# A change to a kernel

A Trainium2 kernel in raw Bass. Each change is traced through the code before it is run; then its result is given, and at the end why.

## The inputs

From the reference program:

~~~python
kernel_name = 'mk_gps_d1_gnn_r8_3b8bc5'
~~~

The reference program's inputs, by name, type and shape:

~~~text
x: float32 [1250, 512]
src: int32 [20000]
dst: int32 [20000]
edge_type_2: int32 [20000]
L0_gnn_basis1: float32 [30, 512, 512]
L0_gnn_att1: float32 [2, 30]
L0_gnn_gate_w1: float32 [2, 512, 1]
L0_gnn_root1: float32 [512, 512]
L0_gnn_bias1: float32 [512]
L0_gnn_basis2: float32 [30, 512, 512]
L0_gnn_att2: float32 [2, 30]
L0_gnn_gate_w2: float32 [2, 512, 1]
L0_gnn_root2: float32 [512, 512]
L0_gnn_bias2: float32 [512]
L0_mix_ln1_g: float32 [2, 512]
L0_mix_ln1_b: float32 [2, 512]
L0_mix_ln2_g: float32 [2, 512]
L0_mix_ln2_b: float32 [2, 512]
L0_mix_Wq: float32 [2, 512, 512]
L0_mix_bq: float32 [2, 512]
L0_mix_Wk: float32 [2, 512, 512]
L0_mix_bk: float32 [2, 512]
L0_mix_Wv: float32 [2, 512, 512]
L0_mix_bv: float32 [2, 512]
L0_mix_Wo: float32 [2, 512, 512]
L0_mix_bo: float32 [2, 512]
L0_mix_proj: float32 [2, 256, 64]
L0_mix_W1: float32 [2, 512, 2048]
L0_mix_b1: float32 [2, 2048]
L0_mix_W2: float32 [2, 2048, 512]
L0_mix_b2: float32 [2, 512]
L0_ffn_Wq: float32 [512, 1024]
L0_ffn_bq: float32 [1024]
L0_ffn_keys: float32 [8, 2, 256, 64]
L0_ffn_w_down: float32 [65536, 512]
L0_ffn_w_up: float32 [65536, 512]
~~~

## The kernel

This version passes the check below. Parts that the changes do not touch are left out, as marked.

~~~python
from contextlib import ExitStack
import concourse.bass as bass
from concourse import mybir
F32 = mybir.dt.float32
I32 = mybir.dt.int32
U32 = mybir.dt.uint32
ALU = mybir.AluOpType
ACT = mybir.ActivationFunctionType
AX = mybir.AxisListType.X
ds = bass.ds
NODES, DIM, EDGES = 1250, 512, 20000
P = 125
TILES = NODES // P
PAIRS = TILES // 2
PT = 2 * P
KC = DIM // 128
BASES, RELS = 30, 2
HEADS, HD, FEATS = 8, 64, 256
HID = 4 * DIM
HC = HID // 128
HH = HC // 2
GROUPS = EDGES // P
CELLS = RELS * NODES * NODES
COLT = RELS * TILES
NORM = HD ** -0.25
EPS_K = 1e-4
EPS_LN = 1e-5
PKH, NKEYS, TOPK, HALF = 8, 256, 8, 64
SLOTS = PKH * TOPK
RING = 16
ROUNDS = SLOTS // RING
DRING = 8
HOLD = 8
MAGIC = float(0x5F3759DF)
def build(nc, a, out):
    with ExitStack() as ctx:
        def sb(name, shape, dt=F32):
            return ctx.enter_context(nc.sbuf_tensor(name, shape, dt))
        def sem(name):
            return ctx.enter_context(nc.semaphore(name))
        def dram(name, shape, dt=F32):
            return nc.dram_tensor(name, shape, dt, kind="Internal").ap()
        adj = dram("adj", [CELLS + 128, 1])
        cells_t = dram("cells_t", [GROUPS, P])
        xn_d = dram("xn_d", [NODES, DIM])
        res_d = dram("res_d", [NODES, DIM])
        adj_zero = adj[0:CELLS, :].rearrange("(z p f w) o -> z p f (w o)", z=5, p=P, f=4)
        adj_2d = adj[0:CELLS, :].rearrange("(k r) o -> k (r o)", r=NODES)
        def tok(ap):
            return ap.rearrange("(t p) d -> p t d", p=P)
        h = sb("h", [P, TILES, DIM])
        ident = sb("ident", [128, 128])
        ones = sb("ones", [HEADS, P])
        zeros = sb("zeros", [128, 128])
        headsel = sb("headsel", [128, KC, HEADS])
        att_b = sb("att_b", [128, 2, RELS * BASES])
        wreg = sb("wreg", [128, 4, 4 * DIM])
        projbd = sb("projbd", [128, 2 * FEATS])
        biasb = sb("biasb", [P, 2, DIM])
        cols = sb("cols", [128, 64])
        big = sb("big", [128, 20480])
        qv = sb("qv", [128, 10200])
        stage = sb("stage", [128, 5120])
        ctx_flat = sb("ctx_flat", [128, 2 * HEADS * (HD + 1)])
        ctx_sb = ctx_flat[:, :].rearrange("p (u d) -> p u d", u=2 * HEADS)
        st6 = sb("st6", [P, TILES, 6])
        mv = sb("mv", [P, TILES, 2])
        rs = sb("rs", [P, 4, TILES])
        small = sb("small", [P, 408])
        psum = [ctx.enter_context(nc.psum_tensor(f"bank{i}", [128, 512], F32)) for i in range(8)]
        def view(region, at, shape, parts=128):
            n = 1
            for s in shape:
                n *= s
            v = region[0:parts, at:at + n]
            if len(shape) == 2:
                v = v.rearrange("p (a b) -> p a b", a=shape[0])
            if len(shape) == 3:
                v = v.rearrange("p (a b c) -> p a b c", a=shape[0], b=shape[1])
            return v
# ... lines 81 to 118 left out
        slabs = [region[0:P, 0:5000].rearrange("p (s c r) -> p s c r", s=2, c=COLT) for region in (wflat, qv)]
# ... lines 120 to 160 left out
        s_const = sem("constants_made")
        s_edge = sem("edges_loaded")
        s_cell = sem("cells_step")
        s_cellp = sem("cells_transposed")
        s_cellsb = sem("cells_t_copied")
        s_cellw = sem("cells_t_written")
        s_cellb = sem("cells_broadcast")
        s_code = sem("edge_code_made")
        s_idx = sem("edge_index_made")
        s_adjz = sem("adjacency_zeroed")
        s_stg = sem("group_index_staged")
        s_adj = sem("group_added")
        s_ln = sem("ln0_step")
        s_xnw = sem("xn_written")
        s_att = sem("att_loaded")
        block = ctx.enter_context(nc.Block())
        cellb = big[0:P, :].rearrange("p (c w) -> p c w", c=PAIRS)
        CHUNK = GROUPS // PAIRS
        e_raw = qv[0:P, 5000:5480].bitcast(I32).rearrange("p (s g) -> p s g", s=3)
        e_f = view(qv, 5480, [3, GROUPS], P)
        cell_ts = view(qv, 5960, [2, P])
        cell, code, flag, trash = (view(ctx_flat, 256 + GROUPS * n, [GROUPS], P) for n in range(4))
        wmask = view(ctx_flat, 256 + 4 * GROUPS, [P], P)
        zbuf = wflat[0:P, 6144:6144 + CELLS // (20 * P)]
        e_idx = sb("e_idx", [P, GROUPS], I32)
        e_cnt = sb("e_cnt", [P, GROUPS])
        g_idx = sb("g_idx", [P, 1], I32)
        g_cnt = sb("g_cnt", [P, 1])
        tick = sb("tick", [1, 12 + 2 + 4 * SLOTS // HOLD])
        holds = [0, 0]
        def hold_dve():
            holds[0] = (holds[0] + 1) % 12
            nc.vector.memset(tick[:, holds[0]:holds[0] + 1], 0.0)
        def hold_pool():
            holds[1] += 1
            return nc.gpsimd.tensor_tensor(tick[:, 11 + holds[1]:12 + holds[1]], ones[0:1, 0:1], ones[0:1, 0:1], ALU.add)
        def rsqrt(dve, s, n, src, c0, w, row=0):
            v, y, t = (rs[:, k, c0:c0 + w] for k in (1, row, 2))
            yi, vi = y.bitcast(I32), v.bitcast(I32)
            nc.vector.tensor_scalar(v, src, EPS_LN, None, ALU.add).then_inc(s, 1)
            dve.wait_ge(s, n + 1)
            nc.vector.tensor_scalar(yi, vi, -0.5, MAGIC, ALU.mult, ALU.add).then_inc(s, 1)
            n += 2
            for _ in range(4):
                dve.wait_ge(s, n)
                nc.vector.tensor_tensor(t, y, y, ALU.mult).then_inc(s, 1)
                dve.wait_ge(s, n + 1)
                nc.vector.tensor_tensor(t, t, v, ALU.mult).then_inc(s, 1)
                dve.wait_ge(s, n + 2)
                nc.vector.tensor_scalar(t, t, -0.5, 1.5, ALU.mult, ALU.add).then_inc(s, 1)
                dve.wait_ge(s, n + 3)
                nc.vector.tensor_tensor(y, y, t, ALU.mult).then_inc(s, 1)
                n += 4
            return n
        RSQ = 18
        LN0_DONE = 3 * TILES + RSQ
        def setup_pool():
# ... lines 218 to 222 left out
            nc.gpsimd.memset(zbuf, 0.0).then_inc(s_const, 1)
            nc.gpsimd.iota(trash.bitcast(I32), pattern=[[0, GROUPS]], base=CELLS, channel_multiplier=1).then_inc(s_const, 1)
            nc.gpsimd.wait_ge(s_const, 7)
            nc.gpsimd.affine_select(out=ident[:, :], in_=ident[:, :], compare_op=ALU.not_equal, fill=1.0, base=0,
# ... lines 227 to 233 left out
        CONSTS = 9 + 2 * KC
        def adjacency_pool(pool):
            pool.wait_ge(s_idx, 4)
            pool.wait_ge(s_adjz, 5 * 16)
            def add_group(g):
                nc.gpsimd.tensor_copy(g_idx[:, :], e_idx[:, ds(g, 1)]).then_inc(s_stg, 1)
                nc.gpsimd.tensor_copy(g_cnt[:, :], e_cnt[:, ds(g, 1)]).then_inc(s_stg, 1)
                pool.wait_ge(s_stg, g * 2 + 2)
                hold_pool()
                nc.gpsimd.indirect_dma_start(
                    out=adj, out_offset=bass.IndirectOffsetOnAxis(ap=g_idx[:, :], axis=0), in_=g_cnt[:, :],
                    in_offset=None, bounds_check=CELLS + 127, oob_is_err=True, compute_op=ALU.add).then_inc(s_adj, 16)
            add_group(0)
            with pool.Fori(1, GROUPS) as g:
                pool.wait_ge(s_adj, g * 16)
                add_group(g)
        def setup_sp(sp):
# ... lines 251 to 255 left out
            attn_loads_sp(sp, 0)
            sp.wait_ge(s_cellsb, 2)
            sp.dma_start(cells_t[0:128, :], cell_ts[:, 0, :]).then_inc(s_cellw, 16)
            sp.dma_start(cells_t[128:GROUPS, :], cell_ts[0:GROUPS - 128, 1, :]).then_inc(s_cellw, 16)
            sp.wait_ge(s_cellw, 32)
            sp.dma_start(cellb[:, :, 0:CHUNK * P], cells_t.rearrange("g p -> (g p)").partition_broadcast(P).rearrange("q (c w) -> q c w", c=PAIRS)).then_inc(s_cellb, 16)
            sp.wait_ge(s_ln, LN0_DONE)
            sp.dma_start(tok(xn_d), h[:, :, :]).then_inc(s_xnw, 16)
            sp.wait_ge(s_const, 7)
            for n in range(5):
                sp.dma_start(adj_zero[n], zbuf.unsqueeze(1).to_broadcast([P, 4, CELLS // (20 * P)])).then_inc(s_adjz, 16)
            sp.wait_ge(s_adjz, 5 * 16)
            wo_load_sp(sp, 0)
        def setup_dve(dve):
            dve.wait_ge(s_edge, 48)
            nc.vector.tensor_copy(e_f, e_raw).then_inc(s_cell, 1)
            dve.wait_ge(s_cell, 1)
            nc.vector.tensor_scalar(e_f[:, 2, :], e_f[:, 2, :], 0.0, float(NODES), ALU.not_equal, ALU.mult).then_inc(s_cell, 1)
            dve.wait_ge(s_cell, 2)
            nc.vector.tensor_tensor(e_f[:, 2, :], e_f[:, 2, :], e_f[:, 1, :], ALU.add).then_inc(s_cell, 1)
            dve.wait_ge(s_cell, 3)
            nc.vector.scalar_tensor_tensor(cell, e_f[:, 2, :], float(NODES), e_f[:, 0, :], ALU.mult, ALU.add).then_inc(s_cell, 1)
            dve.wait_ge(s_cellp, 1)
            nc.vector.tensor_copy(cell_ts[:, 0, :], psum[0][:, 0:P]).then_inc(s_cellsb, 1)
            nc.vector.tensor_copy(cell_ts[0:GROUPS - 128, 1, :], psum[0][0:GROUPS - 128, 128:128 + P]).then_inc(s_cellsb, 1)
            dve.wait_ge(s_xin, 16)
            for t in range(TILES):
                nc.vector.bn_stats(st6[:, t, :], h[:, t, :]).then_inc(s_ln, 1)
            dve.wait_ge(s_ln, TILES)
            for t in range(TILES):
                nc.vector.bn_aggr(mv[:, t, :], st6[:, t, :]).then_inc(s_ln, 1)
            dve.wait_ge(s_ln, 2 * TILES)
            rsqrt(dve, s_ln, 2 * TILES, mv[:, :, 1], 0, TILES)
            dve.wait_ge(s_ln, 2 * TILES + RSQ)
            for t in range(TILES):
                nc.vector.tensor_scalar(h[:, t, :], h[:, t, :], mv[:, t, 0:1], rs[:, 0, t:t + 1], ALU.subtract, ALU.mult).then_inc(s_ln, 1)
        def merge_dve(dve, i, first, count):
            dve.wait_ge(s_cellb, 16)
            for n in range(first, first + count):
                part = big[0:P, ds(i * 4096 + P * n, P)]
                nc.vector.scalar_tensor_tensor(part, part, cell[:, ds(i * CHUNK + n, 1)], wmask,
                                               ALU.is_equal, ALU.mult, accum_out=code[:, ds(i * CHUNK + n, 1)]).then_inc(s_code, 1)
        def edge_index_dve(dve):
            dve.wait_ge(s_code, GROUPS)
            nc.vector.tensor_copy(e_cnt[:, :], code).then_inc(s_idx, 1)
            nc.vector.tensor_scalar(flag, code, 256.0, None, ALU.is_ge).then_inc(s_cell, 1)
            nc.vector.tensor_copy(trash, trash.bitcast(I32)).then_inc(s_cell, 1)
            dve.wait_ge(s_cell, 6)
            nc.vector.tensor_tensor(trash, trash, cell, ALU.subtract).then_inc(s_idx, 1)
            dve.wait_ge(s_idx, 2)
            nc.vector.tensor_tensor(trash, trash, flag, ALU.mult).then_inc(s_idx, 1)
            dve.wait_ge(s_idx, 3)
            nc.vector.tensor_tensor(e_idx[:, :], trash, cell, ALU.add).then_inc(s_idx, 1)
        def setup_pe(pe):
            pe.wait_ge(s_const, CONSTS)
            pe.wait_ge(s_cell, 4)
            nc.tensor.transpose(psum[0][:, 0:P], cell[:, 0:128], ident[0:P, 0:P])
            nc.tensor.transpose(psum[0][0:GROUPS - 128, 128:128 + P], cell[:, 128:GROUPS], ident[0:P, 0:P]).then_inc(s_cellp, 1)
        ADDS = dict(w=13 * 16, pj=32, pjT=1, pjS=4, v1=1, stat=2 * TILES + RSQ, z=TILES, yT_pe=KC * PAIRS, yT=KC * PAIRS, q_pe=KC * PAIRS,
                    sq=2 * KC * PAIRS, k=KC * PAIRS, k_pe=KC * PAIRS, v_pe=TILES, v=TILES, dg_pe=PAIRS, dg=PAIRS,
                    kd_pe=4 * TILES, kmx=4 * TILES, kd=4 * TILES, gmx=5, gmx_pe=2, ksub=TILES, kx=TILES, kf=TILES, ctx_pe=TILES, cT=4, cT_pe=1, ctx=4,
                    qs=PAIRS, qd_pe=4 * TILES, qm=4 * TILES, qn=4 * TILES, qx=4 * TILES, qT_pe=4 * TILES, qT=4 * TILES, o_pe=TILES,
                    rd=2 * TILES, o=2 * TILES, oT_pe=TILES, oT=TILES, at_pe=TILES, hat=2 * TILES, mw=48, ln2=2 * TILES + RSQ,
                    z2=TILES, y2_pe=KC * PAIRS, y2=KC * PAIRS, f1_pe=HC * PAIRS, f1=HC * PAIRS, f2_pe=TILES, hf=2 * TILES)
        m = {name: sem("mix_" + name) for name in ADDS}
        s_comb = sem("bases_added")
        s_comb0 = sem("relation_sums_zeroed")
        s_basis = [sem(f"basis_ring_{n}") for n in range(4)]
        proj_st = ctx_flat[:, 0:256].rearrange("p (k d) -> p k d", k=2)
        W_LOADS = 12 * 16
        BLOCKS = 2 * BASES // PAIRS
        BRING = 4
        def sq1(ap):
            return ap.rearrange("p a b -> p (a b)")
        def wo_load_sp(sp, l):
            sp.wait_ge(m["w"], l * ADDS["w"] + W_LOADS)
            sp.dma_start(wreg[:, 3, :].rearrange("p (k n) -> p k n", k=KC), a["L0_mix_Wo"][l].rearrange("(k p) n -> p k n", p=128)).then_inc(m["w"], 16)
        def attn_loads_sp(sp, l):
            for n, name in enumerate(("Wq", "Wk", "Wv")):
                sp.dma_start(wreg[:, n, :].rearrange("p (k n) -> p k n", k=KC),
                             a["L0_mix_" + name][l].rearrange("(k p) n -> p k n", p=128)).then_inc(m["w"], 16)
            for c, name in ((c_g1, "ln1_g"), (c_b1, "ln1_b"), (c_g2, "ln2_g"), (c_b2, "ln2_b"), (c_bq, "bq"), (c_bk, "bk"), (c_h1, "b1")):
                sp.dma_start(c, a["L0_mix_" + name][l].rearrange("(k p) -> p k", p=128), allow_slow_non_contiguous=True).then_inc(m["w"], 16)
            for b, name in ((b_v, "bv"), (b_o, "bo")):
                sp.dma_start(b, a["L0_mix_" + name][l].partition_broadcast(P)).then_inc(m["w"], 16)
            for s in range(2):
                sp.dma_start(proj_st[:, :, 64 * s:64 * s + 64], a["L0_mix_proj"][l].rearrange("(k p) d -> p k d", p=128)).then_inc(m["pj"], 16)
        def mlp_loads_sp(sp, l):
            sp.wait_ge(m["ctx"], l * ADDS["ctx"] + 4)
            sp.dma_start(w1_sb, a["L0_mix_W1"][l].rearrange("(k p) n -> p k n", p=128)).then_inc(m["mw"], 16)
            sp.dma_start(w2_sb, a["L0_mix_W2"][l].rearrange("(k p) n -> p k n", p=128)).then_inc(m["mw"], 16)
            sp.dma_start(b_2, a["L0_mix_b2"][l].partition_broadcast(P)).then_inc(m["mw"], 16)
        def bases_sp(sp, l=0):
            sp.wait_ge(m["hat"], 2 + 2 * TILES)
            sp.sem_inc(s_comb, 2 * BRING)
            with sp.Fori(0, PAIRS) as i:
                for n in range(BLOCKS):
                    gl, b = n // (BLOCKS // 2), n % (BLOCKS // 2)
                    sp.wait_ge(s_comb, i * (2 * BLOCKS) + 2 * n + 2)
                    sp.dma_start(wreg[:, n % BRING, :].rearrange("p (k n) -> p k n", k=KC),
                                 a[f"L0_gnn_basis{gl + 1}"][ds(i * (BLOCKS // 2) + b, 1), :, :].rearrange("o (k p) n -> p (o k) n", p=128)
                                 ).then_inc(s_basis[n % BRING], 16)
        KD_BANKS = (6, 7, 4, 5)
        def ln1_dve(dve, l):
            n = l * ADDS["stat"]
            for t in range(TILES):
                nc.vector.bn_stats(st6[:, t, :], h[:, t, :]).then_inc(m["stat"], 1)
            dve.wait_ge(m["stat"], n + TILES)
            for t in range(TILES):
                nc.vector.bn_aggr(mv[:, t, :], st6[:, t, :]).then_inc(m["stat"], 1)
            dve.wait_ge(m["stat"], n + 2 * TILES)
            n = rsqrt(dve, m["stat"], n + 2 * TILES, mv[:, :, 1], 0, TILES)
            dve.wait_ge(m["stat"], n)
        def subtract_k(dve, l, t):
            kt = kdash[:, ds(t, 1), :].rearrange("p o (h m) -> p (o h) m", h=HEADS)
            nc.vector.tensor_tensor(kt, kt, sq1(kshift[:, ds(t, 1), :]).unsqueeze(2).to_broadcast([P, HEADS, FEATS]), ALU.subtract).then_inc(m["ksub"], 1)
        def attn1_dve(dve, l):
            dve.wait_ge(m["pjT"], l * ADDS["pjT"] + 1)
            for s in range(2):
                rows = slice(64 * s, 64 * s + 64)
                nc.vector.memset(projbd[rows, FEATS * (1 - s):FEATS * (2 - s)], 0.0).then_inc(m["pjS"], 1)
                nc.vector.tensor_scalar(projbd[rows, FEATS * s:FEATS * s + FEATS], psum[7][rows, 0:FEATS], NORM, None,
                                        ALU.mult).then_inc(m["pjS"], 1)
            if l == 1:
                dve.wait_ge(g_sem[1]["z"], 4 + 2 * TILES)
# ... lines 381 to 391 left out
            def norm1(i):
                dve.wait_ge(m["yT_pe"], l * ADDS["yT_pe"] + i * KC + KC)
                for j in range(2):
                    nc.vector.tensor_scalar(zst[:, j, :], sq1(h[:, ds(i * 2 + j, 1), :]), mv[:, ds(i * 2 + j, 1), 0:1].rearrange("p a b -> p (a b)"),
                                            rs[:, 0, ds(i * 2 + j, 1)], ALU.subtract, ALU.mult).then_inc(m["z"], 1)
            def pair(i, last):
                for c in range(KC):
                    dve.wait_ge(m["k_pe"], l * ADDS["k_pe"] + i * KC + c + 1)
                    nc.vector.tensor_scalar(k_t[:, c, :], psum[4 + c % 2][:, 0:PT], c_bk[:, c:c + 1], None, ALU.add).then_inc(m["k"], 1)
                    if l == 0:
                        merge_dve(dve, i, c * CHUNK // KC, CHUNK // KC)
                for j in range(2):
                    dve.wait_ge(m["v_pe"], l * ADDS["v_pe"] + i * 2 + j + 1)
                    nc.vector.tensor_tensor(v_aug[:, ds(i * 2 + j, 1), :, 0:HD].rearrange("p o h d -> p (o h) d"),
                                            psum[6 + j][0:P, :].rearrange("p (h d) -> p h d", h=HEADS),
                                            b_v.rearrange("p (h d) -> p h d", h=HEADS), ALU.add).then_inc(m["v"], 1)
                if not last:
                    norm1(i + 1)
                dve.wait_ge(m["dg_pe"], l * ADDS["dg_pe"] + i + 1)
                nc.vector.tensor_scalar(diag[:, ds(i * 2, 2), :, :].rearrange("p t s h -> p (t s h)"), psum[0][0:P, 0:32],
                                        0.5 * NORM * NORM, None, ALU.mult).then_inc(m["dg"], 1)
                for n in range(8):
                    j, c = n // 4, n % 4
# ... lines 415 to 425 left out
            dve.wait_ge(m["gmx"], l * ADDS["gmx"] + 2)
            nc.vector.tensor_scalar(kmax_d, ident[0:HEADS, 0:HEADS], kmax_t, None, ALU.mult).then_inc(m["gmx"], 1)
            dve.wait_ge(m["gmx_pe"], l * ADDS["gmx_pe"] + 2)
            nc.vector.tensor_copy(kmax_all, psum[1][0:P, 0:HEADS]).then_inc(m["gmx"], 1)
            dve.wait_ge(m["gmx"], l * ADDS["gmx"] + 4)
            dve.wait_ge(m["dg"], l * ADDS["dg"] + PAIRS)
            nc.vector.tensor_tensor(kshift, diag[:, :, 1, :], kmax_all.unsqueeze(1).to_broadcast([P, TILES, HEADS]), ALU.add).then_inc(m["gmx"], 1)
            dve.wait_ge(m["gmx"], l * ADDS["gmx"] + 5)
            dve.wait_ge(m["kd"], l * ADDS["kd"] + 4 + 4 * TILES)
# ... lines 435 to 454 left out
            def turn(i):
                pe.wait_ge(m["z"], l * ADDS["z"] + i * 2 + 2)
                pe.wait_ge(m["dg"], l * ADDS["dg"] + i + 1)
                for c in range(KC):
                    for j in range(2):
                        mm = nc.tensor.transpose(psum[c // 2][:, 256 * (c % 2) + P * j:256 * (c % 2) + P * j + P],
                                                 zst[:, j, 128 * c:128 * c + 128], ident[0:P, 0:P])
                    mm.then_inc(m["yT_pe"], 1)
# ... lines 463 to 508 left out
        def attn1_act(act, l):
            act.wait_ge(m["w"], l * ADDS["w"] + W_LOADS)
            def scale(i):
                for c in range(KC):
                    act.wait_ge(m["yT_pe"], l * ADDS["yT_pe"] + i * KC + 2 * (c // 2) + 2 + KC)
                    nc.scalar.activation(y_t[:, c, :], psum[c // 2][:, 256 * (c % 2):256 * (c % 2) + PT], ACT.Identity,
                                         bias=c_b1[:, c:c + 1], scale=c_g1[:, c:c + 1]).then_inc(m["yT"], 1)
            def pair(i, last):
                for c in range(KC):
                    act.wait_ge(m["q_pe"], l * ADDS["q_pe"] + i * KC + c + 1)
                    nc.scalar.activation(q_t[:, c, ds(i * PT, PT)], psum[2 + c % 2][:, 0:PT], ACT.Identity,
                                         bias=c_bq[:, c:c + 1])
                    nc.scalar.activation(sq[:, 0, c, :], psum[2 + c % 2][:, 0:PT], ACT.Square, bias=c_bq[:, c:c + 1]).then_inc(m["sq"], 1)
                    act.wait_ge(m["k"], l * ADDS["k"] + i * KC + c + 3)
                    nc.scalar.activation(sq[:, 1, c, :], k_t[:, c, :], ACT.Square).then_inc(m["sq"], 1)
# ... lines 524 to 534 left out
        def attn2_act(act, l):
            act.wait_ge(m["kd"], l * ADDS["kd"] + 4 + 4 * TILES)
            if l == 0:
                act.wait_ge(s_idx, 4)
                act.sem_inc(m["ctx_pe"], 2)
            with act.Fori(0, PAIRS) as i:
                for j in range(2):
                    act.wait_ge(m["ctx_pe"], l * ADDS["ctx_pe"] + i * 2 + j + 1)
                    nc.scalar.activation(v_st[:, j, :], v_aug[:, ds(i * 2 + j, 1), :, :].rearrange("p o h d -> p (o h d)"), ACT.Copy)
                    act.wait_ge(m["ksub"], l * ADDS["ksub"] + i * 2 + j + 1)
                    nc.scalar.activation(kfeat[:, j, :], sq1(kdash[:, ds(i * 2 + j, 1), :]), ACT.Exp).then_inc(m["kx"], 1)
        def attn2_dve(dve, l):
            def pair(i, last):
                for j in range(2):
                    dve.wait_ge(m["kx"], l * ADDS["kx"] + i * 2 + j + 1)
                    nc.vector.tensor_scalar(kfeat[:, j, :], kfeat[:, j, :], EPS_K, None, ALU.add).then_inc(m["kf"], 1)
                    if not last:
                        subtract_k(dve, l, i * 2 + (2 + j))
# ... lines 553 to 579 left out
        STEPS = 2 * KC
        QD_BANKS = (0, 1, 6, 7)
        def attn3_dve(dve, l):
            dve.wait_ge(m["ctx_pe"], l * ADDS["ctx_pe"] + 2 + TILES)
            nc.vector.tensor_copy(q_st, q_t[:, :, 0:PT]).then_inc(m["qs"], 1)
            def pair(i, last):
                def normalize(j):
                    dve.wait_ge(m["o_pe"], l * ADDS["o_pe"] + i * 2 + j + 1)
                    for b in range(2):
                        nc.vector.reciprocal(rden[:, j, 4 * b:4 * b + 4].unsqueeze(2),
                                             psum[4 + b][0:P, 0:4 * (HD + 1)].rearrange("p (h d) -> p h d", h=4)[:, :, HD:HD + 1]).then_inc(m["rd"], 1)
                    dve.wait_ge(m["rd"], l * ADDS["rd"] + i * 4 + 2 * j + 2)
                    for b in range(2):
                        nc.vector.tensor_tensor(o_sb[:, j, 256 * b:256 * b + 256].rearrange("p (h d) -> p h d", h=4),
                                                psum[4 + b][0:P, 0:4 * (HD + 1)].rearrange("p (h d) -> p h d", h=4)[:, :, 0:HD],
                                                rden[:, j, 4 * b:4 * b + 4].unsqueeze(2).to_broadcast([P, 4, HD]), ALU.mult).then_inc(m["o"], 1)
                def residual(j):
                    ht = sq1(h[:, ds(i * 2 + j, 1), :])
                    dve.wait_ge(m["at_pe"], l * ADDS["at_pe"] + i * 2 + j + 1)
                    nc.vector.tensor_tensor(ht, psum[3][0:P, :], ht, ALU.add).then_inc(m["hat"], 1)
                    dve.wait_ge(m["hat"], l * ADDS["hat"] + i * 4 + 2 * j + 3)
                    nc.vector.tensor_tensor(ht, ht, b_o, ALU.add).then_inc(m["hat"], 1)
                for n in range(STEPS + 2):
                    if n == 7:
                        normalize(0)
                    if n < STEPS:
# ... lines 606 to 609 left out
                        nc.vector.scalar_tensor_tensor(qneg[:, n % 4, :], qmax[:, n % 4, :], -1.0,
                                                       diag[:, ds(i * 2 + j, 1), 0, 2 * c:2 * c + 2].rearrange("p o s -> p (o s)"),
                                                       ALU.mult, ALU.subtract).then_inc(m["qn"], 1)
                    if n == STEPS - 1 and not last:
                        nc.vector.tensor_copy(q_st, q_t[:, :, ds(i * PT + PT, PT)]).then_inc(m["qs"], 1)
                    if n >= 2:
                        dve.wait_ge(m["qT_pe"], l * ADDS["qT_pe"] + i * STEPS + (n - 2) + 5)
                        nc.vector.tensor_scalar(qfeat_t[:, n % 2, :], psum[2 + n % 2][:, 0:4 * P], EPS_K, None, ALU.add).then_inc(m["qT"], 1)
                residual(0)
                normalize(1)
# ... lines 620 to 627 left out
                def turn(j):
                    act.wait_ge(m["oT_pe"], l * ADDS["oT_pe"] + i * 2 + j + 1)
                    nc.scalar.activation(o_t[:, j, :], psum[2][:, 0:4 * P], ACT.Copy).then_inc(m["oT"], 1)
# ... lines 631 to 654 left out
                def out_proj(j):
                    pe.wait_ge(m["o"], l * ADDS["o"] + i * 4 + 2 * j + 4)
                    pe.wait_ge(m["oT"], l * ADDS["oT"] + i * 2 + j + 1)
                    for k in range(KC):
                        mm = nc.tensor.transpose(psum[2][:, P * k:P * k + P], o_sb[:, j, 128 * k:128 * k + 128], ident[0:P, 0:P])
                    mm.then_inc(m["oT_pe"], 1)
                def out_mm(j):
                    pe.wait_ge(m["oT"], l * ADDS["oT"] + i * 2 + j + 2)
                    pe.wait_ge(m["hat"], l * ADDS["hat"] + i * 4 + 2 * j + 1)
                    for k in range(KC):
                        mm = nc.tensor.matmul(psum[3][0:P, :], o_t[:, j, P * k:P * k + P], wreg[:, 3, 512 * k:512 * k + 512],
                                              start=(k == 0), stop=(k == KC - 1))
                    mm.then_inc(m["at_pe"], 1)
# ... lines 668 to 701 left out
        def ln2_dve(dve, l):
            n = l * ADDS["ln2"]
            for t in range(TILES):
                nc.vector.bn_stats(st6[:, t, :], h[:, t, :]).then_inc(m["ln2"], 1)
            dve.wait_ge(m["ln2"], n + TILES)
            for t in range(TILES):
                nc.vector.bn_aggr(mv[:, t, :], st6[:, t, :]).then_inc(m["ln2"], 1)
            dve.wait_ge(m["ln2"], n + 2 * TILES)
            rsqrt(dve, m["ln2"], n + 2 * TILES, mv[:, :, 1], 0, TILES, row=3)
            dve.wait_ge(m["ln2"], n + LN2)
        def norm2(dve, l, i):
            dve.wait_ge(m["y2_pe"], l * ADDS["y2_pe"] + i * KC + KC)
            for j in range(2):
                nc.vector.tensor_scalar(zst[:, j, :], sq1(h[:, ds(i * 2 + j, 1), :]), sq1(mv[:, ds(i * 2 + j, 1), 0:1]), rs[:, 3, ds(i * 2 + j, 1)],
                                        ALU.subtract, ALU.mult).then_inc(m["z2"], 1)
        def ffn_take(dve, l, i):
            for j in range(2):
                ht = sq1(h[:, ds(i * 2 + j, 1), :])
                dve.wait_ge(m["f2_pe"], l * ADDS["f2_pe"] + i * 2 + j + 1)
                nc.vector.tensor_tensor(ht, psum[5 + j][0:P, :], ht, ALU.add).then_inc(m["hf"], 1)
                dve.wait_ge(m["hf"], l * ADDS["hf"] + i * 4 + 2 * j + 3)
                nc.vector.tensor_tensor(ht, ht, b_2, ALU.add).then_inc(m["hf"], 1)
        def mlp_dve(dve):
            dve.wait_ge(s_att, 32)
# ... lines 726 to 731 left out
            def combine(i, blocks):
                for n in blocks:
                    gl, b = n // (BLOCKS // 2), n % (BLOCKS // 2)
                    dve.wait_ge(s_basis[n % BRING], i * (16 * BLOCKS // BRING) + 16 * (n // BRING) + 16)
                    dve.wait_ge(s_comb, i * (2 * BLOCKS) + 2 * n + 2 * BRING)
                    for r in range(RELS):
                        nc.vector.scalar_tensor_tensor(wrel[:, gl, r, :], wreg[:, n % BRING, :], att_b[:, gl, ds(i * (BLOCKS // 2) + (r * BASES + b), 1)],
                                                       wrel[:, gl, r, :], ALU.mult, ALU.add).then_inc(s_comb, 1)
            with dve.Fori(0, PAIRS - 1) as i:
                combine(i, range(BLOCKS // 2))
# ... lines 742 to 747 left out
        def ffn_turn_pe(pe, l, i):
            pe.wait_ge(m["z2"], l * ADDS["z2"] + i * 2 + 2)
            for c in range(KC):
                for j in range(2):
                    mm = nc.tensor.transpose(psum[c // 2][:, 256 * (c % 2) + P * j:256 * (c % 2) + P * j + P],
                                             zst[:, j, 128 * c:128 * c + 128], ident[0:P, 0:P])
                mm.then_inc(m["y2_pe"], 1)
        def ffn_body_pe(pe, l, i, between=None):
            pe.wait_ge(m["y2"], l * ADDS["y2"] + i * KC + KC)
            for half in range(2):
# ... lines 758 to 775 left out
        def mlp_start_pe(pe, l):
            pe.wait_ge(m["mw"], l * ADDS["mw"] + 48)
            pe.wait_ge(m["hat"], l * ADDS["hat"] + 2 + 2 * TILES)
        def mlp_pe(pe):
            mlp_start_pe(pe, 0)
            pe.sem_inc(m["f1"], 4)
            pe.sem_inc(m["hf"], 2)
            ffn_turn_pe(pe, 0, 0)
            with pe.Fori(0, PAIRS - 1) as i:
                ffn_body_pe(pe, 0, i, between=lambda: ffn_turn_pe(pe, 0, i + 1))
            ffn_body_pe(pe, 0, PAIRS - 1)
        def ffn_scale_act(act, l, i):
            for c in range(KC):
                act.wait_ge(m["y2_pe"], l * ADDS["y2_pe"] + i * KC + 2 * (c // 2) + 2 + KC)
                nc.scalar.activation(y_t[:, c, :], psum[c // 2][:, 256 * (c % 2):256 * (c % 2) + PT], ACT.Identity,
                                     bias=c_b2[:, c:c + 1], scale=c_g2[:, c:c + 1]).then_inc(m["y2"], 1)
        def ffn_gelu_act(act, l, i):
            for n in range(HC):
                act.wait_ge(m["f1_pe"], l * ADDS["f1_pe"] + i * HC + n + 1)
                nc.scalar.activation(act_t[:, n % HH, :], psum[F1_BANKS[n % 4]][:, 0:PT], ACT.Gelu, bias=c_h1[:, n:n + 1]).then_inc(m["f1"], 1)
        def mlp_act(act):
            ffn_scale_act(act, 0, 0)
            with act.Fori(0, PAIRS - 1) as i:
                ffn_gelu_act(act, 0, i)
                ffn_scale_act(act, 0, i + 1)
            ffn_gelu_act(act, 0, PAIRS - 1)
        g_names = "w x xT_pe xT gt_pe gt z_pe z r agg out xin st".split()
        g_sem = [{n: sem(f"gcn{gl}_{n}") for n in g_names} for gl in range(2)]
        s_slab = [[sem(f"gcn{gl}_slab_{j}") for j in range(2)] for gl in range(2)]
        OUT_DONE = 4 + 2 * TILES
        COMB_DONE = 2 * BRING + 2 * 2 * BASES
        b_g = b_v
        xin = view(stage, 2024, [2, DIM], P)
        def gcn_sp(sp, gl):
            g = g_sem[gl]
            if gl == 0:
                sp.wait_ge(s_comb, COMB_DONE)
                sp.wait_ge(m["hf"], 2 + 2 * TILES)
                sp.wait_ge(s_xnw, 16)
            else:
                sp.wait_ge(g_sem[0]["r"], 2 + TILES)
            sp.dma_start(root_sb, a[f"L0_gnn_root{gl + 1}"].rearrange("(k p) n -> p k n", p=128)).then_inc(g["w"], 16)
            for r in range(RELS):
                sp.dma_start(c_gate[:, :, r], a[f"L0_gnn_gate_w{gl + 1}"][r].rearrange("(k p) o -> p (k o)", p=128), allow_slow_non_contiguous=True).then_inc(g["w"], 16)
            sp.dma_start(b_g, a[f"L0_gnn_bias{gl + 1}"].partition_broadcast(P)).then_inc(g["w"], 16)
            if gl == 0:
                with sp.Fori(0, PAIRS) as i:
                    sp.wait_ge(g["xT_pe"], i * 2 + 2)
                    sp.dma_start(gx, tok(xn_d)[:, ds(i * 2, 2), :]).then_inc(g["x"], 16)
            def load_slab(i, j):
                sp.dma_start(slabs[gl][:, j, :, :], adj_2d[:, ds(i * PT + j * P, P)].rearrange("(c p) r -> p c r", p=P)).then_inc(s_slab[gl][j], 16)
            if gl == 0:
                sp.wait_ge(s_adj, 16 * GROUPS)
                load_slab(0, 0)
                load_slab(0, 1)
            else:
                load_slab(0, 0)
                sp.wait_ge(g["r"], 2 + TILES)
                sp.wait_ge(g_sem[0]["agg"], 2 + TILES)
                load_slab(0, 1)
                attn_loads_sp(sp, 1)
            sp.sem_inc(g["agg"], 2)
            with sp.Fori(1, PAIRS) as i:
                for j in range(2):
                    sp.wait_ge(g["agg"], i * 2 + j + 1)
                    load_slab(i, j)
        def gcn_x_act(act, gl):
            g = g_sem[gl]
            with act.Fori(0, PAIRS) as i:
                act.wait_ge(g["out"], i * 4 + 4)
                act.dma_start(xin, tok(a["x"])[:, ds(i * 2, 2), :]).then_inc(g["xin"], 16)
                act.wait_ge(g["out"], i * 4 + 8)
                act.dma_start(tok(res_d)[:, ds(i * 2, 2), :], gx).then_inc(g["st"], 16)
        def gcn_pe(pe, gl):
# ... lines 850 to 860 left out
                    mm.then_inc(g["xT_pe"], 1)
                for j in range(2):
                    pe.wait_ge(g["xT"], i * 2 + j + 1)
                    for k in range(KC):
                        mm = nc.tensor.matmul(psum[j][0:P, 500:502], gx_t[:, j, P * k:P * k + P], c_gate[:, k, :], start=(k == 0), stop=(k == KC - 1))
                    mm.then_inc(g["gt_pe"], 1)
                    for r in range(RELS):
                        pe.wait_ge(g["z"], i * 4 + 2 * j + r + 1)
                        for k in range(KC):
                            mm = nc.tensor.matmul(psum[2 + 3 * j + r][0:P, :], gx_t[:, j, P * k:P * k + P], wrel[:, gl, r, 512 * k:512 * k + 512],
                                                  start=(k == 0), stop=(k == KC - 1))
                        mm.then_inc(g["z_pe"], 1)
                    pe.wait_ge(g["r"], i * 2 + j + 1)
                    for k in range(KC):
                        mm = nc.tensor.matmul(psum[4 + 3 * j][0:P, :], gx_t[:, j, P * k:P * k + P], root_sb[:, k, :], start=(k == 0), stop=(k == KC - 1))
                    mm.then_inc(g["z_pe"], 1)
            pe.wait_ge(g["z"], 4 + 2 * TILES)
            pe.wait_ge(g["gt"], 2 + TILES)
            pe.sem_inc(g["out"], 4)
            with pe.Fori(0, PAIRS) as i:
                for j in range(2):
                    pe.wait_ge(s_slab[gl][j], i * 16 + 16)
                    pe.wait_ge(g["out"], i * 4 + 2 * j + 1)
                    for c in range(COLT):
                        mm = nc.tensor.matmul(psum[j][0:P, :], slabs[gl][:, j, c, :], zrel[:, c, :], start=(c == 0), stop=(c == COLT - 1))
                    mm.then_inc(g["agg"], 1)
        def gcn_act(act, gl):
            g = g_sem[gl]
            act.sem_inc(g["gt"], 2)
            act.sem_inc(g["xT_pe"], 2)
            with act.Fori(0, PAIRS) as i:
                for j in range(2):
                    act.wait_ge(g["xT_pe"], i * 2 + j + 3)
                    nc.scalar.activation(gx_t[:, j, :], psum[j][:, 0:4 * P], ACT.Copy).then_inc(g["xT"], 1)
                for j in range(2):
                    act.wait_ge(g["gt_pe"], i * 2 + j + 1)
                    nc.scalar.activation(gate[:, j, :], psum[j][0:P, 500:502], ACT.Sigmoid).then_inc(g["gt"], 1)
                    act.wait_ge(g["gt"], i * 2 + j + 3)
                    for r in range(RELS):
                        act.wait_ge(g["z_pe"], i * 6 + 3 * j + r + 1)
                        nc.scalar.activation(sq1(zrel[:, ds(i * 2 + (j + r * TILES), 1), :]), psum[2 + 3 * j + r][0:P, :], ACT.Identity,
                                             scale=gate[:, j, r:r + 1]).then_inc(g["z"], 1)
        def gcn_dve(dve, gl):
# ... lines 904 to 908 left out
            with dve.Fori(0, PAIRS) as i:
# ... lines 910 to 912 left out
                for j in range(2):
                    dve.wait_ge(g["z_pe"], i * 6 + 3 * j + 3)
                    nc.vector.tensor_tensor(sq1(xroot[:, ds(i * 2 + j, 1), :]), psum[4 + 3 * j][0:P, :], b_g, ALU.add).then_inc(g["r"], 1)
            with dve.Fori(0, PAIRS) as i:
                if gl == 1:
                    dve.wait_ge(g["st"], i * 16 + 16)
                for j in range(2):
                    dve.wait_ge(g["agg"], i * 2 + j + 3)
                    t = i * 2 + j
                    dst = sq1(x1[:, ds(t, 1), :]) if gl == 0 else gx[:, j, :]
                    nc.vector.tensor_tensor(dst, psum[j][0:P, :], sq1(xroot[:, ds(t, 1), :]), ALU.add).then_inc(g["out"], 1)
                    dve.wait_ge(g["out"], i * 4 + 2 * j + 5)
                    if gl == 0:
                        nc.vector.tensor_scalar(dst, dst, 0.0, None, ALU.max).then_inc(g["out"], 1)
                    else:
                        dve.wait_ge(g["xin"], i * 16 + 16)
                        nc.vector.tensor_tensor(dst, dst, xin[:, j, :], ALU.add).then_inc(g["out"], 1)
        p_w, p_keys, p_keysT, p_keysS, p_res, p_h, p_ln, p_x, p_xT_pe, p_xT, p_q_pe, p_q, p_s_pe, p_top, p_exp, p_slots, p_vals, p_dn, p_up, p_diag, p_out = (
            sem("mem_" + n) for n in ("weights keys keysT_pe keys_placed residual_in h ln x xT_pe xT q_pe q s_pe top exp slots vals dots_done "
# ... lines 932 to 938 left out
        QB = 4
        EXP_AT = 48
        TAKE_AT = 40
        LN3 = 4 + RSQ
        def landed(t, j, n):
            return t * (16 * 2 * ROUNDS) + 16 * (j * 2 * ROUNDS + n // RING + 1)
# ... lines 945 to 955 left out
            def store(i, j):
                sp.wait_ge(p_out, i * 2 + (j + 2))
                sp.dma_start(tok(out)[:, ds(i * 2 + j, 1), :], acc_of[j].unsqueeze(1)).then_inc(s_out[j], 16)
# ... lines 959 to 994 left out
        def mem_pe(pe):
# ... lines 996 to 1007 left out
            def scores(t, j, hh):
                pe.wait_ge(p_q, t * PKH + (j * PKH + hh + 1))
                pe.wait_ge(p_top, t * TOPN + (j * TOPN + 4 * max(hh - 1, 0) + 16))
                nc.tensor.matmul(psum[3 + hh % 2][0:P, :], pq_t[:, hh, :], keybd[:, hh, :], start=True, stop=True).then_inc(p_s_pe, 1)
            def queries(b):
                for hh in range(QB * b, QB * b + QB):
                    for k in range(KC):
                        mm = nc.tensor.matmul(psum[1 + b][:, P * (hh % QB):P * (hh % QB) + P], wqf[:, k, 128 * hh:128 * hh + 128],
                                              xl_t[:, P * k:P * k + P], start=(k == 0), stop=(k == KC - 1), skip_group_check=True)
                mm.then_inc(p_q_pe, 1)
            def turn(t, j):
                pe.wait_ge(p_x, t + (j + 1))
                for k in range(KC):
                    mm = nc.tensor.transpose(psum[0][:, P * k:P * k + P], xl[:, j % 2, 128 * k:128 * k + 128], ident[0:P, 0:P])
                mm.then_inc(p_xT_pe, 1)
                pe.wait_ge(p_xT, t + (j + 1))
                queries(0)
                queries(1)
            def rows(t, j, first, n):
                if first == 0:
                    pe.wait_ge(p_out, t + (j + 1))
                for s in range(first, first + n):
                    pe.wait_ge(p_diag, t * SLOTS + (j * SLOTS + s + 2))
                    pe.wait_ge(s_row[s % RING], landed(t, j, SLOTS + s))
                    nc.tensor.matmul(psum[7][0:P, :], diags[:, s % DRING, :], ring[s % RING], start=(s == 0), stop=(s == SLOTS - 1),
                                     skip_group_check=True).then_inc(p_up, 1)
            def tile(t, j):
                scores(t, j + 1, 0)
                scores(t, j + 1, 1)
                for hh in range(2, PKH):
                    rows(t, j, 2 * hh - 4, 2)
                    scores(t, j + 1, hh)
                rows(t, j, 2 * PKH - 4, SLOTS - 2 * PKH + 4)
# ... lines 1041 to 1054 left out
        def mem_act(act):
            act.wait_ge(p_keysT, 1)
            act.wait_ge(p_w, 32)
            for s in range(2):
                for b in range(4):
                    rows = slice(64 * s, 64 * s + 64)
                    nc.scalar.activation(keybd[rows, 2 * b:2 * b + 2, NKEYS * s:NKEYS * s + NKEYS],
                                         psum[2 + b][rows, :].rearrange("p (h m) -> p h m", h=2), ACT.Copy).then_inc(p_keysS, 1)
            ffn_scale_act(act, 1, 0)
            ffn_gelu_act(act, 1, 0)
            def turn(t, j):
                act.wait_ge(p_xT_pe, t + (j + 1))
                nc.scalar.activation(xl_t, psum[0][:, 0:4 * P], ACT.Copy).then_inc(p_xT, 1)
                for hh in range(PKH):
                    b = hh // QB
                    if hh % QB == 0:
                        act.wait_ge(p_q_pe, t * 2 + (2 * j + b + 1))
                    nc.scalar.activation(pq_t[:, hh, :], psum[1 + b][:, P * (hh % QB):P * (hh % QB) + P], ACT.Identity,
                                         bias=c_bqf[:, hh:hh + 1]).then_inc(p_q, 1)
            def exps(t, j):
                act.wait_ge(p_exp, t * 2 + (2 * j + 1))
                nc.scalar.activation(probs.rearrange("p h k -> p (h k)"), probs.rearrange("p h k -> p (h k)"), ACT.Exp).then_inc(p_exp, 1)
            def place(t, j, first, n):
                if first == 0:
                    act.wait_ge(p_vals, t + (j + 1))
                for s in range(first, first + n):
                    act.wait_ge(p_up, t * SLOTS + (j * SLOTS + s - DRING + 1 + RING))
                    nc.scalar.activation(diags[:, s % DRING, :], ident[0:P, 0:P], ACT.Copy, scale=vals[:, s:s + 1]).then_inc(p_diag, 1)
            def tile(t, j):
                place(t, j, 0, EXP_AT)
                exps(t, j + 1)
                place(t, j, EXP_AT, SLOTS - EXP_AT)
# ... lines 1087 to 1100 left out
            def step(ins, sync=True):
                nonlocal n
                ins.then_inc(p_top, 1)
                n += 1
                if sync:
                    dve.wait_ge(p_top, t * TOPN + n)
                    hold_dve()
# ... lines 1108 to 1139 left out
        TOPN = 4 * PKH + 2 + 2 * PKH + 4 + 6 + 1 + 3
# ... lines 1141 to 1161 left out
            def norm3(t, j):
                nc.vector.tensor_scalar(xl[:, j, :], sq1(h[:, ds(t, 1), :]), mvm[:, j, 0:1], rs[:, 0, j:j + 1], ALU.subtract, ALU.mult).then_inc(p_x, 1)
            def dots(i, j, first=0, n=SLOTS):
                for s in range(first, first + n):
                    dve.wait_ge(s_row[s % RING], landed(i * 2, j, s))
                    nc.vector.tensor_tensor_reduce(out=ring[s % RING], in0=ring[s % RING], in1=xl[:, j, :], scale=1.0, scalar=0.0,
                                                   op0=ALU.mult, op1=ALU.add, accum_out=inner[:, s:s + 1]).then_inc(p_dn, 1)
            def weigh(i, j):
                dve.wait_ge(p_dn, i * (2 * SLOTS) + ((j + 1) * SLOTS))
                dve.wait_ge(p_diag, i * (2 * SLOTS) + (j * SLOTS + 1))
                nc.vector.scalar_tensor_tensor(vals, inner, 0.0, probs.rearrange("p h k -> p (h k)"), ALU.max, ALU.mult).then_inc(p_vals, 1)
            def take(i, j):
                dve.wait_ge(s_out[j], i * 16 + 16)
                dve.wait_ge(p_up, i * (2 * SLOTS) + (RING + (j + 1) * SLOTS))
                nc.vector.tensor_tensor(acc_of[j], psum[7][0:P, :], sq1(h[:, ds(i * 2 + j, 1), :]), ALU.add).then_inc(p_out, 1)
# ... lines 1177 to 1208 left out
        def _(sp):
            setup_sp(sp)
            mlp_loads_sp(sp, 0)
            bases_sp(sp)
            gcn_sp(sp, 0)
            gcn_sp(sp, 1)
            wo_load_sp(sp, 1)
            mlp_loads_sp(sp, 1)
            mem_sp(sp)
        @block.gpsimd
        def _(pool):
            setup_pool()
            adjacency_pool(pool)
            mem_pool(pool)
        @block.tensor
        def _(pe):
            setup_pe(pe)
            for l in range(2):
                attn1_pe(pe, l)
                attn2_pe(pe, l)
                attn3_pe(pe, l)
                if l == 0:
                    mlp_pe(pe)
                    gcn_pe(pe, 0)
                    gcn_pe(pe, 1)
            mem_pe(pe)
        @block.scalar
        def _(act):
            for l in range(2):
                attn1_act(act, l)
                attn2_act(act, l)
                attn3_act(act, l)
                if l == 0:
                    mlp_act(act)
                    gcn_act(act, 0)
                    gcn_act(act, 1)
                    gcn_x_act(act, 1)
            mem_act(act)
        @block.vector
        def _(dve):
            setup_dve(dve)
            for l in range(2):
                attn1_dve(dve, l)
                attn2_dve(dve, l)
                attn3_dve(dve, l)
                if l == 0:
                    mlp_dve(dve)
                    ln1_dve(dve, 1)
                    gcn_dve(dve, 0)
                    gcn_dve(dve, 1)
            mem_dve(dve)
def kernel(**inputs):
# ... lines 1261 to 1265 left out
    for name, value in inputs.items():
        v = np.ascontiguousarray(value)
        arrays["in_" + name] = v
        aps[name] = nc.dram_tensor("in_" + name, v.shape, mybir.dt.from_np(v.dtype), kind="ExternalInput").ap()
    out = nc.dram_tensor("out", (NODES, DIM), F32, kind="ExternalOutput").ap()
# ... lines 1271 to 1274 left out
~~~

## The check

Each version is built for the chip and then run in the instruction-level simulator with its race detector on. The run must end, and the outputs must be finite and agree with the reference within bounds. A version can fail by a data race, a semaphore race, a deadlock, NaN or inf, wrong values, a read of memory that it has not written, or a refusal by the build. The simulator fills memory that was never written with NaN and refuses most reads of bytes that still belong to an earlier tile.

## Change 1, to the kernel above

~~~diff
--- before.py
+++ after.py
@@ -45,7 +45,7 @@
         xn_d = dram("xn_d", [NODES, DIM])
         res_d = dram("res_d", [NODES, DIM])
         adj_zero = adj[0:CELLS, :].rearrange("(z p f w) o -> z p f (w o)", z=5, p=P, f=4)
-        adj_2d = adj[0:CELLS, :].rearrange("(k r) o -> k (r o)", r=NODES)
+        adj_t = adj[0:CELLS, :].rearrange("(t p n) o -> t p (n o)", p=P, n=COLT * P)
         def tok(ap):
             return ap.rearrange("(t p) d -> p t d", p=P)
         h = sb("h", [P, TILES, DIM])
@@ -179,6 +179,7 @@
         e_raw = qv[0:P, 5000:5480].bitcast(I32).rearrange("p (s g) -> p s g", s=3)
         e_f = view(qv, 5480, [3, GROUPS], P)
         cell_ts = view(qv, 5960, [2, P])
+        e_q = qv[0:P, 6210:6530].bitcast(I32).rearrange("p (s g) -> p s g", s=2)
         cell, code, flag, trash = (view(ctx_flat, 256 + GROUPS * n, [GROUPS], P) for n in range(4))
         wmask = view(ctx_flat, 256 + 4 * GROUPS, [P], P)
         zbuf = wflat[0:P, 6144:6144 + CELLS // (20 * P)]
@@ -274,7 +275,17 @@
             dve.wait_ge(s_cell, 2)
             nc.vector.tensor_tensor(e_f[:, 2, :], e_f[:, 2, :], e_f[:, 1, :], ALU.add).then_inc(s_cell, 1)
             dve.wait_ge(s_cell, 3)
-            nc.vector.scalar_tensor_tensor(cell, e_f[:, 2, :], float(NODES), e_f[:, 0, :], ALU.mult, ALU.add).then_inc(s_cell, 1)
+            for n, row in enumerate((0, 2)):
+                nc.vector.tensor_scalar(e_q[:, n, :], e_f[:, row, :], 4195.0, None, ALU.mult).then_inc(s_cell, 1)
+            dve.wait_ge(s_cell, 5)
+            nc.vector.tensor_scalar(e_q, e_q, 19, None, ALU.logical_shift_right).then_inc(s_cell, 1)
+            nc.vector.scalar_tensor_tensor(e_f[:, 0, :], e_f[:, 2, :], float(COLT * P), e_f[:, 0, :], ALU.mult, ALU.add).then_inc(s_cell, 1)
+            dve.wait_ge(s_cell, 7)
+            nc.vector.tensor_copy(e_f[:, 1:3, :], e_q).then_inc(s_cell, 1)
+            dve.wait_ge(s_cell, 8)
+            nc.vector.tensor_tensor(e_f[:, 1, :], e_f[:, 1, :], e_f[:, 2, :], ALU.subtract).then_inc(s_cell, 1)
+            dve.wait_ge(s_cell, 9)
+            nc.vector.scalar_tensor_tensor(cell, e_f[:, 1, :], float(COLT * P * P - P), e_f[:, 0, :], ALU.mult, ALU.add).then_inc(s_cell, 1)
             dve.wait_ge(s_cellp, 1)
             nc.vector.tensor_copy(cell_ts[:, 0, :], psum[0][:, 0:P]).then_inc(s_cellsb, 1)
             nc.vector.tensor_copy(cell_ts[0:GROUPS - 128, 1, :], psum[0][0:GROUPS - 128, 128:128 + P]).then_inc(s_cellsb, 1)
@@ -300,7 +311,7 @@
             nc.vector.tensor_copy(e_cnt[:, :], code).then_inc(s_idx, 1)
             nc.vector.tensor_scalar(flag, code, 256.0, None, ALU.is_ge).then_inc(s_cell, 1)
             nc.vector.tensor_copy(trash, trash.bitcast(I32)).then_inc(s_cell, 1)
-            dve.wait_ge(s_cell, 6)
+            dve.wait_ge(s_cell, 12)
             nc.vector.tensor_tensor(trash, trash, cell, ALU.subtract).then_inc(s_idx, 1)
             dve.wait_ge(s_idx, 2)
             nc.vector.tensor_tensor(trash, trash, flag, ALU.mult).then_inc(s_idx, 1)
@@ -308,7 +319,7 @@
             nc.vector.tensor_tensor(e_idx[:, :], trash, cell, ALU.add).then_inc(s_idx, 1)
         def setup_pe(pe):
             pe.wait_ge(s_const, CONSTS)
-            pe.wait_ge(s_cell, 4)
+            pe.wait_ge(s_cell, 10)
             nc.tensor.transpose(psum[0][:, 0:P], cell[:, 0:128], ident[0:P, 0:P])
             nc.tensor.transpose(psum[0][0:GROUPS - 128, 128:128 + P], cell[:, 128:GROUPS], ident[0:P, 0:P]).then_inc(s_cellp, 1)
         ADDS = dict(w=13 * 16, pj=32, pjT=1, pjS=4, v1=1, stat=2 * TILES + RSQ, z=TILES, yT_pe=KC * PAIRS, yT=KC * PAIRS, q_pe=KC * PAIRS,
@@ -823,7 +834,9 @@
                     sp.wait_ge(g["xT_pe"], i * 2 + 2)
                     sp.dma_start(gx, tok(xn_d)[:, ds(i * 2, 2), :]).then_inc(g["x"], 16)
             def load_slab(i, j):
-                sp.dma_start(slabs[gl][:, j, :, :], adj_2d[:, ds(i * PT + j * P, P)].rearrange("(c p) r -> p c r", p=P)).then_inc(s_slab[gl][j], 16)
+                flat = slabs[gl][:, j, :, :].rearrange("p c r -> p (c r)")
+                for rows in (slice(0, 112), slice(112, P)):
+                    sp.dma_start(flat[rows, :], adj_t[ds(i * 2 + j, 1), rows, :].rearrange("o p n -> p (o n)")).then_inc(s_slab[gl][j], 16)
             if gl == 0:
                 sp.wait_ge(s_adj, 16 * GROUPS)
                 load_slab(0, 0)
@@ -879,7 +892,7 @@
             pe.sem_inc(g["out"], 4)
             with pe.Fori(0, PAIRS) as i:
                 for j in range(2):
-                    pe.wait_ge(s_slab[gl][j], i * 16 + 16)
+                    pe.wait_ge(s_slab[gl][j], i * 32 + 32)
                     pe.wait_ge(g["out"], i * 4 + 2 * j + 1)
                     for c in range(COLT):
                         mm = nc.tensor.matmul(psum[j][0:P, :], slabs[gl][:, j, c, :], zrel[:, c, :], start=(c == 0), stop=(c == COLT - 1))
~~~

### Trace

1. The hunks in order.
- H1: `adj_2d` is replaced by `adj_t`, a view [t, p, n] of `adj[0:CELLS]` with p=125, n=2500.
- H2: new I32 view `e_q` = `qv[0:P, 6210:6530]`, shape [125, 2, 160].
- H3: in `setup_dve`, one instruction that writes `cell` becomes seven, touching `e_q`, `e_f`, `cell`, `s_cell`.
- H4: the `edge_index_dve` wait on `s_cell` goes from 6 to 12.
- H5: the `setup_pe` wait on `s_cell` goes from 4 to 10.
- H6: `load_slab` issues two DMAs (rows 0:112, 112:125) into `slabs[gl][:, j]`, each adding 16 to `s_slab[gl][j]`.
- H7: the PE wait on `s_slab[gl][j]` becomes `i * 32 + 32`.

2. Shapes. CELLS = 2·1250·1250 = 3,125,000, COLT = 20, and 125·2500 = 312,500, so t = 10 = TILES. `flat` is [125, 2500], and `adj_t[ds(i*2+j,1), rows, :]` is [112, 2500] or [13, 2500]. t runs 0, 1 before the loop and reaches 2·4+1 = 9 on the last trip. No printed line still names `adj_2d`.

3. Layout. Let a = `e_f[:,0]` (0..1249) and k = `e_f[:,2]` after the add (0..2499). The old cell was k·1250 + a, and slab t held element [p, c, r] = adj_2d[c·125+p, t·125+r]. With k = 125c + p and a = 125t + r, the new address must be t·312500 + p·2500 + c·125 + r. The code computes (t − c)·(312500 − 125) + k·2500 + a. Expanded: 312500t − 125t − 312500c + 125c + 312500c + 2500p + 125t + r = 312500t + 2500p + 125c + r. The two agree. Test with k=2499, a=1249: c=19, t=9, p=124, r=124. The code gives −10·312375 + 6,247,500 + 1249 = 3,124,999 = CELLS − 1.

4. Does the multiply and shift give floor(x/125)? 4195·125 = 524,375 against 2^19 = 524,288, an excess of 87. For x = 125q + s, x·4195 = q·524288 + 87q + 4195s. The worst case is q=19, s=124: 1653 + 520,180 = 521,833 < 524,288, so the quotient is q. The largest product is 2499·4195 = 10,483,305 < 2^24, an exact integer in fp32, so the I32 write needs no rounding. The largest intermediates are 6,248,749 and 19·312375 = 5,935,125 in magnitude, also exact.

5. Which quotient lands where? n=0 takes row 0, so `e_q[:,0]` = t; n=1 takes row 2, so `e_q[:,1]` = c. `tensor_copy(e_f[:, 1:3, :], e_q)` puts t in row 1 and c in row 2, and the subtract gives t − c in row 1. Row 0 holds k·2500 + a by then. This is the formula of step 3.

6. Legality of the shift. `tensor_scalar(e_q, e_q, 19, None, logical_shift_right)` has I32 input and output in SBUF on VectorE, exactly in place. The Trainium skill, "DVE: scalar operands, raw-bit mode, write accounting and state across instructions", states that logical shifts are exact on the 32-bit lane in raw-bit mode and that an immediate there is a raw bit pattern. The operand is the integer 19, below the saturation at 32. How the builder encodes it, the Trainium skill does not say. The other new instructions have all SBUF inputs starting at partition 0, one quadrant.

7. `s_cell` counts. Copy →1, flag multiply →2, add →3, the two multiplies →4, 5, shift →6, row-0 update →7, copy →8, subtract →9, `cell` →10. `edge_index_dve` adds two →11, 12. The PE wait of 10 and the VectorE wait of 12 both match. All increments come from VectorE, whose queue is strict FIFO.

8. Same-engine hazards among the new instructions.
- The multiplies read rows 0 and 2 after wait 3 and write disjoint halves of `e_q`.
- The shift reads `e_q` after `wait_ge(s_cell, 5)`.
- The row-0 update overwrites row 0, which the first multiply read; wait 5 covers it. It shares no bytes with the shift beside it.
- The copy reads `e_q` and overwrites row 2, which the row-0 update read; `wait_ge(s_cell, 7)` needs both done.
- The subtract follows wait 8, and the `cell` write follows wait 9.

Each dependent pair has its wait between it.

9. The bytes of `e_q`. `e_raw` is 5000:5480, `e_f` 5480:5960, `cell_ts` 5960:6210, so 6210:6530 touches none of them and lies within 10200. The two multiplies write all 320 words on 125 partitions before the shift reads them. Does another user of `qv` cover these bytes during setup? The other views of `qv` are left out (lines 81 to 160). Printed later writers (`q_t`, `v_aug`) follow PE work, and PE starts only after `s_cell` ≥ 10, which comes after the last read of `e_q` (count 8). The printed SP loads before `s_cellsb` go to `wreg`, columns, biases and `proj_st`; lines 251 to 255 are left out. `slabs[1]` uses `qv` 0:5000 only.

10. Can the slab wait be met by a mix of increments? Each `s_slab[gl][j]` now receives two DMAs per load. The Trainium skill, "DMA: Bandwidth & Descriptors", warns that two DMAs in flight on one semaphore can satisfy a partial count early. The wait here is for the full total of everything issued, provided the next load has not been issued. Trip i=0: PE waits 32. Load (1, j) waits `agg` ≥ 2+j+1. `agg` starts at 2 from `sp.sem_inc`, and the PE matmul group (0,0) makes it 3, group (0,1) makes it 4. So load (1,0) follows matmul (0,0), which follows the wait for 32. Trip i=2: the wait is 96, and load (3, j) needs `agg` ≥ 7+j, raised by group (2, j). Last trip i=4: the wait is 160 = 5 loads·32. No later increment can arrive before each wait is passed, and each count is reached.

11. Reuse of the slab. Both new DMAs sit behind the same `agg` wait, so neither overwrites a slot that PE still reads; the increment sits on the last matmul and matmuls complete in order. The two DMAs write disjoint partitions, 0:112 and 112:125, and together cover the 125 rows PE reads. The DMA start at partition 112 takes its partitions from dim 0 of the pattern. For gl=1, `load_slab(0,0)` and `load_slab(0,1)` keep their waits and the same destination bytes.

12. DRAM order. The reads of `adj` follow `sp.wait_ge(s_adj, 16 * GROUPS)`, and gl=1 comes later on SP. All of 0:CELLS is zeroed through `adj_zero`. The new cell map is a bijection on the same range, so the duplicate merge by `is_equal` and the trash rows at CELLS and above behave as before, within `bounds_check`.

13. Weighing. The arithmetic, counts and coverage all close, and no printed line shows a fault. The riskiest new access is the PE read of a slab filled by two DMAs on one semaphore, closed by `pe.wait_ge(s_slab[gl][j], i * 32 + 32)` together with `sp.wait_ge(g["agg"], i * 2 + j + 1)`. The remaining doubts are the encoding of the shift immediate and the unseen layout of `qv`. The forecast is a pass.

Verdict before the run: it passes the check (chance of passing: 80 in 100).

### Result

The version passed the check. It also gave the right result on a Trainium2 chip.

## Why change 1 passed

A near version failed with a data race:

~~~text
RaceCondition: Single-core race (core 0)
WRITE(qv) without proper synchronization with prior op READ(qv) which is DVE instruction #7, but this WRITE is only synchronized with DVE instructions through #6.
Prior Instruction I-6654 : DVE TensorScalarPtr out=[dt.float32@qv_set+5480:[[10200, 125], [1, 160]]] in=[dt.float32@qv_set+5800:[[10200, 125], [1, 160]], 2500, dt.float32@qv_set+5480:[[10200, 125], [1, 160]]] op0=AluOpType.mult reverse0=False op1=AluOpType.add reverse1=False apply_transpose=False is_tensor_scalar_addr=False is_scalar_tensor_tensor=True is_tensor_tensor_scan=False negate_second_output=False  update:S[cells_step]++1
[cut]
~~~

From that version to this one:

~~~diff
--- before.py
+++ after.py
@@ -281,5 +281,5 @@
             nc.vector.tensor_scalar(e_q, e_q, 19, None, ALU.logical_shift_right).then_inc(s_cell, 1)
             nc.vector.scalar_tensor_tensor(e_f[:, 0, :], e_f[:, 2, :], float(COLT * P), e_f[:, 0, :], ALU.mult, ALU.add).then_inc(s_cell, 1)
-            dve.wait_ge(s_cell, 6)
+            dve.wait_ge(s_cell, 7)
             nc.vector.tensor_copy(e_f[:, 1:3, :], e_q).then_inc(s_cell, 1)
             dve.wait_ge(s_cell, 8)
~~~

The tightest place is the chain of new VectorE instructions on `e_f`. The row-0 update, `scalar_tensor_tensor(e_f[:, 0, :], e_f[:, 2, :], float(COLT * P), ...)`, reads row 2 and makes the 7th increment of `s_cell`. The next instruction, `tensor_copy(e_f[:, 1:3, :], e_q)`, overwrites rows 1 and 2. `dve.wait_ge(s_cell, 7)` holds the copy until both the shift (6) and that update (7) have completed.

The near version waited for 6, which covers only the shift. Its message names I-6654 as the reader, DVE instruction #7, with output `qv_set+5480` (row 0) and input `qv_set+5800` (row 2, 5480 + 2·160). It says the write is synchronized only through #6. The writer's line is cut; it is likely the copy, since the changed wait stands directly before it.

The deciding rule comes from the message: a write must be synchronized with an earlier read of the same bytes, even when both are VectorE instructions. The Trainium skill, "VectorE: DVE Perf Modes", measures stale data for a same-engine read after a write; it does not say this for a write after a read. The near version on a chip: not run.

The address formula and the slab wait `i * 32 + 32` also hold, and the chip result was right.

The trace in hindsight. The forecast was right, and step 8 decided it: it named the copy overwriting row 2 and closed it with `wait_ge(s_cell, 7)`, the very line the near version lacked. Step 13 ranked the slab semaphore as riskiest, while the near failure lay in step 8's pair. Step 9 rested on left-out lines for the other views of `qv` and on a guess that `q_t` and `v_aug` lie there. Step 6 left the encoding of the shift immediate open. The pass and the right chip result settle both doubts for these inputs.

To carry over. When a change adds a chain of VectorE instructions in raw Bass that reuses rows of one buffer, count the semaphore value of every earlier reader of the bytes an instruction overwrites, not only of the producer of its input. Unless something else, such as an explicit drain, already orders the write after those reads, the wait must reach the highest of those counts, because the race detector reports a VectorE write after a read of the same bytes that it is not synchronized with.
